# A change to a kernel

A Trainium2 kernel in Tile for eight cores. Each change is traced through the code before it is run; then its result is given, and at the end why.

## The inputs

From the reference program:

~~~python
kernel_name = 'mk_prb_d1_jaxref_r8_70d9e1'
~~~

The reference program's inputs, by name, type and shape, before any split over the cores:

~~~text
L0_attn_hidden_states: bfloat16 [1, 2048, 256]
L0_attn_Wq: bfloat16 [256, 256]
L0_attn_bq: bfloat16 [256]
L0_attn_Wk: bfloat16 [256, 256]
L0_attn_bk: bfloat16 [256]
L0_attn_Wv: bfloat16 [256, 256]
L0_attn_bv: bfloat16 [256]
L0_attn_Wo: bfloat16 [256, 256]
L0_attn_bo: bfloat16 [256]
L0_ffn_router_w: bfloat16 [8, 256]
L0_ffn_gate_w: bfloat16 [8, 176, 256]
L0_ffn_up_w: bfloat16 [8, 176, 256]
L0_ffn_down_w: bfloat16 [8, 256, 176]
~~~

## The kernel

This version passes the check below.

~~~python
import math
import numpy as np
import concourse.bass as bass
import concourse.tile as tile
from concourse import mybir
BF = mybir.dt.bfloat16
F32 = mybir.dt.float32
ACT = mybir.ActivationFunctionType
ALU = mybir.AluOpType
AX = mybir.AxisListType
N_CORES = 8
SEQ, HID, HEADS, HD = 2048, 256, 16, 16
E, I = 8, 176
IC = I // 2
START = math.ceil(0.1 * SEQ)
RECENT = math.ceil(0.25 * SEQ)
TOK = SEQ // N_CORES
SLOT0 = 2
SLOTS = [2, 3, 4, 5, 6, 7]
NKEY = {s: 128 for s in SLOTS}
NKEY[7] = START - 128
FRAC = 0.4375
SPAN = 304.0
GROUP = [list(range(N_CORES))]
EW = 2 * 2 * I + 2 * HID
BUDGET = {2: (0, 4), 3: (3, 3), 4: (3, 3), 5: (0, 4), 6: (3, 3), 7: (3, 3), 8: (0, 4), 9: (4, 4), 10: (4, 4), 11: (4, 11)}
CON = 128 + 128 + E + 2 + 4
def input_shard_spec():
    cores = ("core_a", "core_b", "hbm")
    return {
        "L0_ffn_gate_w": (cores, None, None),
        "L0_ffn_up_w": (cores, None, None),
        "L0_ffn_down_w": (cores, None, None),
    }
def _tables():
    import ml_dtypes
    theta = 1.0 / 10000.0 ** (np.arange(0, HD, 2, dtype=np.float32) / HD)
    d = np.arange(HD)
    sign = np.where(d % 2 == 0, 1.0, -1.0)
    tab = np.zeros((N_CORES, 128, 3, 2, HD), np.float32)
    p = np.arange(128)
    for r in range(N_CORES):
        for t, tok in enumerate((((r + 10) % 16) * 128 + p, r * TOK + 2 * p, r * TOK + 2 * p + 1)):
            ang = tok.astype(np.float32)[:, None] * theta[d // 2][None, :]
            tab[r, :, t, 0] = np.cos(ang)
            tab[r, :, t, 1] = np.sin(ang) * sign
    con = np.zeros((128, CON), np.float32)
    con[:, :128] = np.eye(128)
    for j in range(4):
        con[32 * j:32 * j + 16, 128 + 32 * j + 16] = -FRAC
        con[32 * j:32 * j + 16, 128 + 32 * j + 17] = -(1.0 - FRAC)
    con[:, 256:256 + E] = np.arange(E)
    row = np.arange(128) % 32
    con[:, 256 + E] = np.where(row == 17, SPAN, 0.0)
    con[:, 257 + E] = np.where(row == 17, 0.0, 3e38)
    return tab.astype(ml_dtypes.bfloat16), con.astype(ml_dtypes.bfloat16)
def kernel(tc: tile.TileContext, ins: dict, outs: list) -> None:
    nc = tc.nc
    x = ins["L0_attn_hidden_states"][0]
    out = outs[0][0]
    tab_np, con_np = _tables()
    tab_d = nc.inline_tensor(tab_np, name="rope")
    con_d = nc.inline_tensor(con_np, name="consts")
    def flat(ap):
        return ap.rearrange("p a b -> p (a b)")
    eng = mybir.EngineType
    with (
        tc.manual_schedule(engines={eng.PE, eng.Activation, eng.DVE, eng.Pool}),
        tc.sbuf_pool(name="big", bufs=1) as sb,
        tc.sbuf_pool(name="work", bufs=2) as wk,
        tc.sbuf_pool(name="pp", bufs=6) as pp,
        tc.psum_pool(name="ps", bufs=3) as ps,
        tc.psum_pool(name="po", bufs=1) as po,
        tc.psum_pool(name="pm", bufs=1) as pm,
    ):
        def spsum(shape, dt, nm):
            return ps.tile(shape, dt, tag="s", name=nm)
        def mpsum(shape, dt, nm):
            return pm.tile(shape, dt, tag="m", name=nm)
        nc.scalar.preload_act_table_set("natural_log_exp_and_others")
        con = sb.tile([128, CON], BF, name="con")
        xs = sb.tile([128, 3, HID], BF, name="xs")
        tab = sb.tile([128, 3, 2, HD], BF, name="tab")
        w_k = sb.tile([128, 2, HID], BF, name="w_k")
        w_q = sb.tile([128, 2, HID], BF, name="w_q")
        w_v = sb.tile([128, 2, HID], BF, name="w_v")
        w_o = sb.tile([128, 2, HID], BF, name="w_o")
        brow = sb.tile([1, 4, HID], BF, name="brow")
        rw = sb.tile([E, HID], BF, name="rw")
        wg = sb.tile([IC, 2, HID], BF, name="wg")
        wu = sb.tile([IC, 2, HID], BF, name="wu")
        wd = sb.tile([128, 2, I], BF, name="wd")
        def wload(eng, dst, nm):
            eng.dma_start(out=dst[:], in_=ins[nm][:, :].rearrange("(t p) d -> p t d", p=128))
        def bload(eng, i, nm):
            eng.dma_start(out=brow[:, i, :], in_=ins[nm][None, :])
        pid = nc.sync.partition_id()
        nc.scalar.dma_start(out=con[:], in_=con_d[:, :])
        wload(nc.scalar, w_k, "L0_attn_Wk")
        kblk = (pid + 10) & 15
        nc.sync.dma_start(out=xs[:, 0, :], in_=x[bass.ds(kblk * 128, 128), :])
        nc.sync.dma_start(out=xs[:, 1:3, :], in_=x[bass.ds(pid * TOK, TOK), :].rearrange("(p t) d -> p t d", t=2))
        nc.sync.dma_start(out=tab[:], in_=tab_d[bass.ds(pid, 1), :, :, :, :].rearrange("o p a b c -> (o p) a b c"))
        wload(nc.sync, w_q, "L0_attn_Wq")
        wload(nc.gpsimd, w_v, "L0_attn_Wv")
        bload(nc.gpsimd, 0, "L0_attn_bk")
        bload(nc.gpsimd, 1, "L0_attn_bq")
        bload(nc.gpsimd, 2, "L0_attn_bv")
        nc.sync.dma_start(out=wg[:], in_=ins["L0_ffn_gate_w"][0].rearrange("(c p) d -> p c d", p=IC))
        nc.sync.dma_start(out=wu[:], in_=ins["L0_ffn_up_w"][0].rearrange("(c p) d -> p c d", p=IC))
        nc.sync.dma_start(out=wd[:], in_=ins["L0_ffn_down_w"][0].rearrange("(c p) i -> p c i", p=128))
        nc.gpsimd.dma_start(out=rw[:], in_=ins["L0_ffn_router_w"][:, :])
        bload(nc.gpsimd, 3, "L0_attn_bo")
        wload(nc.sync, w_o, "L0_attn_Wo")
        ident = con[:, 0:128]
        maskc = con[:, 128:256]
        eps = sb.tile([128, 1], F32, name="eps")
        nc.vector.memset(eps[:], 1e-5)
        ones = sb.tile([128, 128], BF, name="ones")
        nc.vector.memset(ones[:], 1.0)
        kpad = sb.tile([128, HEADS, 32], BF, name="kpad")
        nc.vector.memset(kpad[:], 0.0)
        nc.vector.memset(kpad[:, :, 16:18], 1.0)
        qpad = sb.tile([128, 2, HEADS, 32], BF, name="qpad")
        nc.vector.memset(qpad[:], 0.0)
        ew = sb.tile([128, EW], BF, name="ew")
        nc.vector.memset(ew[:, 4 * I:], 0.0)
        vx = sb.tile([128, HEADS, 32], BF, name="vx")
        nc.gpsimd.memset(vx[:], 1.0)
        wop = sb.tile([128, 2, HEADS, 32], BF, name="wop")
        scr = sb.tile([1, 8], BF, name="scr")
        st = sb.tile([128, 3, 6], F32, name="st")
        mv = sb.tile([128, 3, 2], F32, name="mv")
        lnv = sb.tile([128, 3], F32, name="lnv")
        rstd = sb.tile([128, 3], F32, name="rstd")
        xn = sb.tile([128, 3, HID], BF, name="xn")
        def stats(t):
            nc.vector.bn_stats(out=st[:, t, :], in_=xs[:, t, :])
        def aggr(t):
            nc.vector.bn_aggr(out=mv[:, t, :], in_=st[:, t, :])
        def rs(t0, t1):
            nc.scalar.activation(lnv[:, t0:t1], mv[:, t0:t1, 1], ACT.Ln, bias=eps[:])
            nc.scalar.activation(rstd[:, t0:t1], lnv[:, t0:t1], ACT.Exp, scale=-0.5)
        def norm(t):
            nc.vector.tensor_scalar(
                out=xn[:, t, :], in0=xs[:, t, :], scalar1=mv[:, t, 0:1], scalar2=rstd[:, t:t + 1],
                op0=ALU.subtract, op1=ALU.mult,
            )
        def wT_ps(w, nm):
            p = spsum([128, 2, HID], BF, nm + "_ps")
            for hc in range(2):
                for et in range(2):
                    nc.tensor.transpose(p[:, hc, et * 128:(et + 1) * 128], w[:, et, hc * 128:(hc + 1) * 128], ident)
            return p
        def tok_T(srcs, nm):
            n = len(srcs)
            p = spsum([128, 2, n, 128], BF, nm + "_ps")
            for hc in range(2):
                for k, s in enumerate(srcs):
                    nc.tensor.transpose(p[:, hc, k, :], s[:, hc * 128:(hc + 1) * 128], ident)
            t = sb.tile([128, 2, n, 128], BF, name=nm)
            nc.scalar.copy(t[:], p[:])
            return t
        def bias(dst, b):
            nc.tensor.matmul(dst, lhsT=ones[0:1, :], rhs=brow[0:1, b, :], start=True, stop=False)
        def project(dst, xt, t, w):
            for hc in range(2):
                nc.tensor.matmul(dst, lhsT=xt[:, hc, t, :], rhs=w[:, hc, :], start=False, stop=hc == 1)
        def rope_mul(src, t0, k, nm):
            t = sb.tile([128, HEADS, HD], BF, name=nm)
            nc.vector.tensor_tensor(
                out=t[:], in0=src.rearrange("p (h d) -> p h d", d=HD),
                in1=tab[:, t0, k, :][:, None, :].broadcast_to([128, HEADS, HD]), op=ALU.mult,
            )
            return t
        def rope_add(dst, tt):
            u, v, o = (z.rearrange("p h (d two) -> p h d two", two=2) for z in (tt[0][:], tt[1][:], dst))
            for b in range(2):
                nc.vector.tensor_add(o[:, :, :, b], u[:, :, :, b], v[:, :, :, 1 - b])
        wkT = sb.tile([128, 2, HID], BF, name="wkT")
        wqT = sb.tile([128, 2, HID], BF, name="wqT")
        wvT = sb.tile([128, 2, HID], BF, name="wvT")
        rT = sb.tile([128, 2, E], BF, name="rT")
        xrT = sb.tile([128, 2, 2, 128], BF, name="xrT")
        wk_ps = wT_ps(w_k, "wk")
        nc.scalar.copy(wkT[:], wk_ps[:])
        stats(0)
        aggr(0)
        rs(0, 1)
        wv_ps = wT_ps(w_v, "wv")
        nc.scalar.copy(wvT[:], wv_ps[:])
        kps = po.tile([128, 2 * HID], F32, tag="o", name="kps")[:, 0:HID]
        bias(kps, 0)
        wq_ps = wT_ps(w_q, "wq")
        stats(1)
        stats(2)
        norm(0)
        aggr(1)
        aggr(2)
        rs(1, 3)
        xkT = tok_T([xn[:, 0, :]], "xkT")
        xrp = mpsum([128, 2, 2, 128], BF, "xrp")
        for hc in range(2):
            for t in range(2):
                nc.tensor.transpose(xrp[:, hc, t, :], xs[:, 1 + t, hc * 128:(hc + 1) * 128], ident)
        project(kps, xkT, 0, wkT)
        nc.vector.tensor_copy(wqT[:], wq_ps[:])
        norm(1)
        norm(2)
        nc.scalar.copy(xrT[:], xrp[:])
        xqT = tok_T([xn[:, t, :] for t in (1, 2)], "xqT")
        qps = [spsum([128, HID], F32, "qps0")]
        bias(qps[0][:], 1)
        vps = mpsum([128, HID], F32, "vps")
        bias(vps[:], 2)
        project(vps[:], xkT, 0, wvT)
        rope_add(kpad[:, :, 0:HD], [rope_mul(kps, 0, k, f"kr{k}") for k in range(2)])
        project(qps[0][:], xqT, 0, wqT)
        nc.scalar.copy(vx[:, :, 0:HD], vps[:].rearrange("p (h d) -> p h d", d=HD))
        ktp = spsum([128, 4, 128], BF, "ktp")
        for m in range(4):
            nc.tensor.transpose(ktp[:, m, :], kpad[:, 4 * m:4 * m + 4, :], ident)
        kown = sb.tile([128, 4, 128], BF, name="kown")
        nc.scalar.copy(kown[:], ktp[:])
        qps.append(spsum([128, HID], F32, "qps1"))
        bias(qps[1][:], 1)
        project(qps[1][:], xqT, 1, wqT)
        rtp = mpsum([128, 2, E], BF, "rtp")
        for hc in range(2):
            nc.tensor.transpose(rtp[:, hc, :], rw[:, hc * 128:(hc + 1) * 128], con[0:E, 0:E])
        nc.scalar.copy(rT[:], rtp[:])
        rope_add(qpad[:, 0, :, 0:HD], [rope_mul(qps[0][:], 1, k, f"qr0{k}") for k in range(2)])
        sown = sb.tile([128, 8], BF, name="sown")
        nc.vector.tensor_reduce(out=sown[:, 0:4], in_=kown[:], axis=AX.X, op=ALU.max)
        nc.vector.tensor_reduce(out=sown[:, 4:8], in_=kown[:], axis=AX.X, op=ALU.min)
        rope_add(qpad[:, 1, :, 0:HD], [rope_mul(qps[1][:], 2, k, f"qr1{k}") for k in range(2)])
        gup = spsum([128, 2, 2 * I], BF, "gup")
        for hc in range(2):
            for k, w in enumerate((wg, wu)):
                for ic in range(2):
                    nc.tensor.transpose(
                        gup[:, hc, k * I + ic * IC:k * I + (ic + 1) * IC],
                        w[:, ic, hc * 128:(hc + 1) * 128], con[0:IC, 0:IC],
                    )
        nc.scalar.copy(ew[:, 0:4 * I].rearrange("p (c f) -> p c f", c=2), gup[:])
        lgp = mpsum([128, 3, E], F32, "lgp")
        for t in range(2):
            for hc in range(2):
                nc.tensor.matmul(lgp[:, t, :], lhsT=xrT[:, hc, t, :], rhs=rT[:, hc, :], start=hc == 0, stop=hc == 1)
        for hc in range(2):
            nc.tensor.matmul(lgp[:, 2, :], lhsT=ones[:], rhs=rT[:, hc, :], start=hc == 0, stop=hc == 1)
        dnp = spsum([IC, 2, HID], BF, "dnp")
        for hc in range(2):
            for ic in range(2):
                nc.tensor.transpose(dnp[:, ic, hc * 128:(hc + 1) * 128], wd[:, hc, ic * IC:(ic + 1) * IC], ident)
        nc.scalar.copy(ew[0:IC, 4 * I:EW].rearrange("p (c f) -> p c f", c=2), dnp[:])
        qT01 = spsum([128, 2, TOK], F32, "qT01")
        qT23 = po.tile([128, 2, TOK], F32, tag="o", name="qT23")
        qT = [qT01[:, 0, :], qT01[:, 1, :], qT23[:, 0, :], qT23[:, 1, :]]
        q0 = [sb.tile([128, TOK], BF, name=f"q0{m}") for m in range(4)]
        qn = [sb.tile([128, TOK], BF, name=f"qn{m}") for m in range(4)]
        for m in range(4):
            for t in range(2):
                nc.tensor.matmul(
                    qT[m][:, t * 128:(t + 1) * 128], lhsT=qpad[:, t, 4 * m:4 * m + 4, :], rhs=ident,
                    start=t == 0 and m % 2 == 0, stop=False, skip_group_check=True,
                )
        for m in range(4):
            nc.scalar.copy(q0[m][:], qT[m])
            nc.scalar.activation(qn[m][:], qT[m], ACT.Relu, scale=-1.0)
        cs = sb.tile([128, E], F32, name="cs")
        lg = sb.tile([128, 2, E], F32, name="lg")
        top = sb.tile([128, 2, 8], F32, name="top")
        idx = sb.tile([128, 2, 8], mybir.dt.uint32, name="idx")
        idxf = sb.tile([128, 2], F32, name="idxf")
        oh = sb.tile([128, 2, E], BF, name="oh")
        dd = sb.tile([128, 2], F32, name="dd")
        wt = sb.tile([128, 2], F32, name="wt")
        ohT = sb.tile([8, 2, 128], BF, name="ohT")
        mask_d = nc.dram_tensor("mask_d", [E, TOK], BF)
        mk = sb.tile([128, E, TOK], BF, name="mk")
        def router_top():
            nc.vector.tensor_scalar_mul(cs[:], lgp[:, 2, :], -1.0)
            for t in range(2):
                nc.vector.scalar_tensor_tensor(
                    out=lg[:, t, :], in0=cs[:], scalar=mv[:, 1 + t, 0:1], in1=lgp[:, t, :], op0=ALU.mult, op1=ALU.add
                )
            for t in range(2):
                nc.vector.max(out=top[:, t, :], in_=lg[:, t, :])
            for t in range(2):
                nc.vector.max_index(out=idx[:, t, :], in_max=top[:, t, :], in_values=lg[:, t, :])
        def router_onehot():
            nc.vector.tensor_copy(idxf[:], idx[:, :, 0])
            for t in range(2):
                nc.vector.tensor_scalar(
                    out=oh[:, t, :], in0=con[:, 256:256 + E], scalar1=idxf[:, t:t + 1], scalar2=None, op0=ALU.is_equal
                )
            ohp = mpsum([8, 2, 128], BF, "ohp")
            for t in range(2):
                nc.tensor.transpose(ohp[:, t, :], oh[:, t, :], ident)
            return ohp
        def router_mask(ohp):
            nc.vector.tensor_copy(ohT[:], ohp[:])
            nc.sync.dma_start(out=mask_d[:, :], in_=flat(ohT[:]))
            nc.sync.dma_start(out=mk[:], in_=mask_d[:, :][None, :, :].broadcast_to([128, E, TOK]))
            nc.vector.tensor_sub(dd[:], top[:, :, 1], top[:, :, 0])
            nc.vector.tensor_mul(dd[:], dd[:], rstd[:, 1:3])
        def gathered(shape, nm):
            return sb.tile([128, N_CORES] + shape, BF, name=nm)
        kall = [gathered([256], f"kall{i}") for i in range(2)]
        vall = [gathered([256], f"vall{i}") for i in range(2)]
        sall = gathered([8], "sall")
        ewa = [gathered([2 * I], f"ewa{i}") for i in range(2)]
        ewd = gathered([2 * HID], "ewd")
        parts = [
            (kall[0], flat(kown[:, 0:2, :])), (sall, sown[:]), (vall[0], flat(vx[:, 0:8, :])),
            (ewa[0], ew[:, 0:2 * I]), (ewa[1], ew[:, 2 * I:4 * I]), (kall[1], flat(kown[:, 2:4, :])), (vall[1], flat(vx[:, 8:16, :])),
            (ewd, ew[:, 4 * I:]),
        ]
        kst = sb.tile([128, 2, 4], F32, name="kst")
        kd = [sb.tile([128, 2, 128], BF, name=f"kd{m}") for m in range(4)]
        def shift_key(m):
            for k in range(2):
                nc.vector.tensor_scalar_mul(kd[m][:, k, :], maskc, kst[:, k, m:m + 1])
        def shift_mm(m):
            for k, src in enumerate((q0, qn)):
                nc.tensor.matmul(
                    qT[m], lhsT=kd[m][:, k, :], rhs=src[m][:], start=False, stop=k == 1, skip_group_check=True
                )
        def shift_out(m):
            nc.vector.tensor_scalar(
                out=qa[m][:], in0=qT[m], scalar1=con[:, 256 + E:257 + E], scalar2=con[:, 257 + E:258 + E],
                op0=ALU.add, op1=ALU.min,
            )
        otile = {}
        obuf = [sb.tile([128, TOK], BF, name=f"ob{m}") for m in range(4)]
        obT = [sb.tile([128, 8, 32], BF, name=f"obT{k}") for k in range(2)]
        for t in obT:
            nc.gpsimd.memset(t[:], 0.0)
        lmin = sb.tile([128, 4], F32, name="lmin")
        PAIRS = ((2, 3), (4, 5), (6, 7))
        def scores(m, pair, order=(2, 3, 0, 1)):
            s = [spsum([128, 2, 2, TOK], F32, "sc") for _ in range(2)]
            for ci, c in enumerate(pair):
                for j in order:
                    nc.tensor.matmul(
                        s[j // 2][:, j % 2, ci, :],
                        lhsT=kall[m // 2][32 * j:32 * j + 32, c, (m % 2) * 128:(m % 2 + 1) * 128],
                        rhs=qa[m][32 * j:32 * j + 32, :], start=ci == 0, stop=ci == 1, tile_position=(32 * j, 0),
                        skip_group_check=True,
                    )
            return s
        def exps(s, mid=None):
            p = []
            for k in range(2):
                t = pp.tile([128, 2, 2, TOK], BF, name="p")
                nc.scalar.activation(
                    t[:].rearrange("p a b c -> p (a b c)"), s[k][:].rearrange("p a b c -> p (a b c)"), ACT.Exp, scale=0.25
                )
                p.append(t)
                if k == 0 and mid is not None:
                    mid()
            return p
        def new_o(m):
            otile[m] = po.tile([128, 2 * TOK], F32, tag="o", name="o")
        def pv(m, pair, p):
            if m not in otile:
                new_o(m)
            o = otile[m][:, 0:TOK]
            for ci, c in enumerate(pair):
                n = NKEY[c]
                for j in range(4):
                    h = 4 * (m % 2) + j
                    nc.tensor.matmul(
                        o[32 * j:32 * j + 32, :], lhsT=vall[m // 2][0:n, c, 32 * h:32 * h + 32],
                        rhs=p[j // 2][0:n, j % 2, ci, :],
                        start=c == SLOTS[0], stop=c == SLOTS[-1], tile_position=(0, 32 * j), skip_group_check=True,
                    )
        def finish_half(m):
            ot = wk.tile([128, 8, 32], F32, name="ot")
            nc.vector.transpose(ot[:].rearrange("p a b -> p (a b)"), otile[m][:, 0:TOK])
            rl = wk.tile([128, 8], F32, name="rl")
            nc.vector.tensor_scalar_max(rl[:], ot[:, :, 16], 1e-35)
            nc.vector.tensor_reduce(out=lmin[:, m:m + 1], in_=rl[:], axis=AX.X, op=ALU.min)
            nc.vector.reciprocal(rl[:], rl[:])
            nc.vector.tensor_tensor(
                out=obT[m % 2][:, :, 0:HD], in0=ot[:, :, 0:HD], in1=rl[:, :, None].broadcast_to([128, 8, HD]), op=ALU.mult)
            nc.vector.transpose(obuf[m][:], flat(obT[m % 2][:]))
        woT = sb.tile([128, 4, HID], BF, name="woT")
        xm = [sb.tile([128, 2, TOK], BF, name=f"xm{e}") for e in range(E)]
        actT = sb.tile([128, 2, TOK], BF, name="actT")
        nc.gpsimd.memset(actT[:], 0.0)
        am = [[sb.tile([128, 2, 128], BF, name=f"am{t}{e}") for e in range(E)] for t in range(2)]
        gsb = [sb.tile([128, 2, I], F32, name=f"gsb{t}") for t in range(2)]
        sgs = [sb.tile([128, I], F32, name=f"sg{t}") for t in range(2)]
        act = [sb.tile([128, I], BF, name=f"act{t}") for t in range(2)]
        gu = {}
        def wo_T():
            wop_ps = mpsum([128, 4, HID], BF, "wop_ps")
            for m in range(4):
                for et in range(2):
                    nc.tensor.transpose(wop_ps[:, m, et * 128:(et + 1) * 128], wop[:, et, 4 * m:4 * m + 4, :], ident)
            nc.vector.tensor_copy(woT[:], wop_ps[:])
        def top_weight():
            nc.scalar.activation(wt[:], dd[:], ACT.Exp)
            nc.vector.tensor_scalar_add(wt[:], wt[:], 1.0)
            nc.vector.reciprocal(wt[:], wt[:])
        def mask_x():
            for e in range(E):
                nc.vector.tensor_tensor(
                    out=xm[e][:], in0=xqT[:].rearrange("p c t k -> p c (t k)"),
                    in1=mk[:, e, :][:, None, :].broadcast_to([128, 2, TOK]), op=ALU.mult,
                )
        def mask_a(t):
            for e in range(E):
                nc.vector.tensor_tensor(
                    out=am[t][e][:], in0=actT[:, :, t * 128:(t + 1) * 128],
                    in1=mk[:, e, t * 128:(t + 1) * 128][:, None, :].broadcast_to([128, 2, 128]), op=ALU.mult)
        def gate_up(t, e, hc):
            if e == 0 and hc == 0:
                gu[t] = mpsum([128, 2, I], F32, "gu")
            nc.tensor.matmul(
                flat(gu[t][:]), lhsT=xm[e][:, hc, t * 128:(t + 1) * 128],
                rhs=ewa[hc][:, e, :],
                start=e == 0 and hc == 0, stop=e == E - 1 and hc == 1,
            )
            if e == E - 1 and hc == 1:
                nc.vector.tensor_copy(gsb[t][:], gu[t][:])
        def silu(t):
            sg = sgs[t]
            nc.scalar.activation(sg[:], gsb[t][:, 0, :], ACT.Exp, scale=-1.0)
            nc.vector.tensor_scalar_add(sg[:], sg[:], 1.0)
            nc.vector.reciprocal(sg[:], sg[:])
            nc.vector.scalar_tensor_tensor(
                out=gsb[t][:, 0, :], in0=gsb[t][:, 0, :], scalar=wt[:, t:t + 1], in1=sg[:], op0=ALU.mult, op1=ALU.mult)
            nc.vector.tensor_mul(act[t][:], gsb[t][:, 1, :], gsb[t][:, 0, :])
        def act_T(t, m):
            new_o(m)
            ap = otile[m][0:IC, TOK:2 * TOK].bitcast(BF)[:, 0:256].rearrange("p (c k) -> p c k", c=2)
            for ic in range(2):
                nc.tensor.transpose(ap[:, ic, :], act[t][:, ic * IC:(ic + 1) * IC], ident)
            nc.vector.tensor_copy(actT[0:IC, :, t * 128:(t + 1) * 128], ap)
            mask_a(t)
        def y_mm(t, lhsT, rhs, start=False):
            nc.tensor.matmul(gu["y"][:, t, :], lhsT=lhsT, rhs=rhs, start=start, stop=False, skip_group_check=True)
        def y_bias():
            gu["y"] = mpsum([128, 2, HID], F32, "y")
            for t in range(2):
                y_mm(t, ones[0:1, :], brow[0:1, 3, :], start=t == 0)
        def down(t, e, ic):
            y_mm(t, am[t][e][:, ic, :], ewd[:, e, ic * HID:(ic + 1) * HID])
        def wo(m):
            for t in range(2):
                y_mm(t, obuf[m][:, t * 128:(t + 1) * 128], woT[:, m, :])
        ei = [(e, k) for e in range(E) for k in range(2)]
        fill = [lambda t=t, e=e, k=k: gate_up(t, e, k) for t in range(2) for e, k in ei]
        fill += [lambda t=t, e=e, k=k: down(t, e, k) for t in range(2) for e, k in ei]
        fill += [lambda m=m: wo(m) for m in range(3)]
        def run_fill(n):
            for _ in range(min(n, len(fill))):
                fill.pop(0)()
        qa = [sb.tile([128, TOK], BF, name=f"qa{m}") for m in range(4)]
        units = [(m, pair) for m in range(4) for pair in PAIRS]
        with tc.collective(replica_groups=GROUP, shared_outs=[d[:] for d, _ in parts], sems=len(parts)) as cc:
            def send(k):
                dst, src = parts[k]
                return cc.remote_dma_broadcast_einops(dst[:], src, remote_sem=cc.sems[k], repeat="R p f -> S p R f")
            def receive(k):
                cc.wait_inc(cc.sems[k], incs[k], acquire=[parts[k][0][:]])
            incs = [send(k) for k in range(4)]
            nc.gpsimd.memset(wop[:], 0.0)
            nc.gpsimd.tensor_copy(wop[:, :, :, 0:HD], w_o[:].rearrange("p c (h d) -> p c h d", d=HD))
            for k in range(3):
                receive(k)
            nc.vector.tensor_reduce(
                out=kst[:, 0, :], in_=sall[:, SLOT0:, 0:4].rearrange("p r m -> p m r"), axis=AX.X, op=ALU.max)
            nc.vector.tensor_reduce(
                out=kst[:, 1, :], in_=sall[:, SLOT0:, 4:8].rearrange("p r m -> p m r"), axis=AX.X, op=ALU.min)
            nc.vector.tensor_sub(kst[:, 1, :], kst[:, 0, :], kst[:, 1, :])
            shift_key(0)
            shift_mm(0)
            router_top()
            shift_out(0)
            s = scores(*units[0], order=(0, 1, 2, 3))
            router_mask(router_onehot())
            nc.gpsimd.tensor_copy(scr[0:1, :], ohT[0:1, 1, 120:])
            incs.append(send(4))
            nc.gpsimd.tensor_copy(scr[:], mk[0:1, E - 1, TOK - 8:])
            incs += [send(k) for k in range(5, len(parts))]
            for k in range(3, len(parts)):
                receive(k)
        for m in (1, 2, 3):
            shift_key(m)
        for m in (1, 2, 3):
            shift_mm(m)
        for m in (1, 2, 3):
            shift_out(m)
        for u, (m, pair) in enumerate(units):
            before, after = BUDGET.get(u, (0, 0))
            p = exps(s, {5: lambda: silu(0), 8: lambda: silu(1)}.get(u))
            if u == 2:
                top_weight()
                mask_x()
            if u == 8:
                y_bias()
            run_fill(before)
            if u + 1 < len(units):
                s = scores(*units[u + 1])
            if u == 1:
                wo_T()
            run_fill(after)
            if u == 6:
                act_T(0, m)
            if u == 9:
                act_T(1, m)
            pv(m, pair, p)
            if pair == PAIRS[-1]:
                finish_half(m)
        run_fill(len(fill))
        res = sb.tile([128, 2, HID], BF, name="res")
        allr = [sb.tile([128, N_CORES, HID], BF, name=f"allr{t}") for t in range(2)]
        y = gu["y"]
        wo(3)
        for t in range(2):
            nc.vector.tensor_add(res[:, t, :], y[:, t, :], xs[:, 1 + t, :])
        with tc.collective(replica_groups=GROUP, shared_outs=[a[:] for a in allr], sems=2) as cc:
            incs = [
                cc.remote_dma_broadcast_einops(allr[t][:], res[:, t, :], remote_sem=cc.sems[t], repeat="R p f -> S p R f")
                for t in range(2)
            ]
            for t in range(2):
                cc.wait_inc(cc.sems[t], incs[t], acquire=[allr[t][:]])
                nc.gpsimd.memset(scr[0:1, t:t + 1], 0.0)
        o4 = out.rearrange("(r p t) d -> p r t d", p=128, t=2)
        for t in range(2):
            nc.sync.dma_start(out=o4[:, :, t, :], in_=allr[t][:])
~~~

## The check

Each version is built for the chip and then run in the instruction-level simulator with its race detector on. The run must end, and the outputs must be finite and agree with the reference within bounds. A version can fail by a data race, a semaphore race, a deadlock, NaN or inf, wrong values, a read of memory that it has not written, or a refusal by the build. The simulator fills memory that was never written with NaN and refuses most reads of bytes that still belong to an earlier tile. Tile gives a tile its slot at its first write; tiles of one tag take their slots in the order in which the code first writes them, while other ready work may be reordered; a deadlock over slots is found when the kernel is built. The race detector takes semaphore waits and drains, with what follows from them, as order. Queue order serves between TensorE's matmuls and transposes, except in the row-tile case below; on another engine it does not order a compute instruction's write after an earlier compute instruction's read, whatever the distance. It also counts as data races, when nothing orders them, two engines on one PSUM bank and 32-partition quadrant, reads included; two matmuls from different row tiles of one tiling mode into one bank and quadrant; and two Pool instructions in which different Q7 cores both read or both write the same 16 partitions, the cores being counted from each operand's start partition. A wait on an engine's compute instruction covers its earlier compute instructions. Most reads of SBUF or PSUM bytes last written under another tensor's name are refused, padding included.

## Change 1, to the kernel above

~~~diff
--- before.py
+++ after.py
@@ -102,7 +102,6 @@
         nc.sync.dma_start(out=xs[:, 1:3, :], in_=x[bass.ds(pid * TOK, TOK), :].rearrange("(p t) d -> p t d", t=2))
         nc.sync.dma_start(out=tab[:], in_=tab_d[bass.ds(pid, 1), :, :, :, :].rearrange("o p a b c -> (o p) a b c"))
         wload(nc.sync, w_q, "L0_attn_Wq")
-        wload(nc.gpsimd, w_v, "L0_attn_Wv")
         bload(nc.gpsimd, 0, "L0_attn_bk")
         bload(nc.gpsimd, 1, "L0_attn_bq")
         bload(nc.gpsimd, 2, "L0_attn_bv")
@@ -110,6 +109,7 @@
         nc.sync.dma_start(out=wu[:], in_=ins["L0_ffn_up_w"][0].rearrange("(c p) d -> p c d", p=IC))
         nc.sync.dma_start(out=wd[:], in_=ins["L0_ffn_down_w"][0].rearrange("(c p) i -> p c i", p=128))
         nc.gpsimd.dma_start(out=rw[:], in_=ins["L0_ffn_router_w"][:, :])
+        wload(nc.gpsimd, w_v, "L0_attn_Wv")
         bload(nc.gpsimd, 3, "L0_attn_bo")
         wload(nc.sync, w_o, "L0_attn_Wo")
         ident = con[:, 0:128]
@@ -180,94 +180,7 @@
         wkT = sb.tile([128, 2, HID], BF, name="wkT")
         wqT = sb.tile([128, 2, HID], BF, name="wqT")
         wvT = sb.tile([128, 2, HID], BF, name="wvT")
-        rT = sb.tile([128, 2, E], BF, name="rT")
-        xrT = sb.tile([128, 2, 2, 128], BF, name="xrT")
-        wk_ps = wT_ps(w_k, "wk")
-        nc.scalar.copy(wkT[:], wk_ps[:])
-        stats(0)
-        aggr(0)
-        rs(0, 1)
-        wv_ps = wT_ps(w_v, "wv")
-        nc.scalar.copy(wvT[:], wv_ps[:])
-        kps = po.tile([128, 2 * HID], F32, tag="o", name="kps")[:, 0:HID]
-        bias(kps, 0)
-        wq_ps = wT_ps(w_q, "wq")
-        stats(1)
-        stats(2)
-        norm(0)
-        aggr(1)
-        aggr(2)
-        rs(1, 3)
-        xkT = tok_T([xn[:, 0, :]], "xkT")
-        xrp = mpsum([128, 2, 2, 128], BF, "xrp")
-        for hc in range(2):
-            for t in range(2):
-                nc.tensor.transpose(xrp[:, hc, t, :], xs[:, 1 + t, hc * 128:(hc + 1) * 128], ident)
-        project(kps, xkT, 0, wkT)
-        nc.vector.tensor_copy(wqT[:], wq_ps[:])
-        norm(1)
-        norm(2)
-        nc.scalar.copy(xrT[:], xrp[:])
-        xqT = tok_T([xn[:, t, :] for t in (1, 2)], "xqT")
-        qps = [spsum([128, HID], F32, "qps0")]
-        bias(qps[0][:], 1)
-        vps = mpsum([128, HID], F32, "vps")
-        bias(vps[:], 2)
-        project(vps[:], xkT, 0, wvT)
-        rope_add(kpad[:, :, 0:HD], [rope_mul(kps, 0, k, f"kr{k}") for k in range(2)])
-        project(qps[0][:], xqT, 0, wqT)
-        nc.scalar.copy(vx[:, :, 0:HD], vps[:].rearrange("p (h d) -> p h d", d=HD))
-        ktp = spsum([128, 4, 128], BF, "ktp")
-        for m in range(4):
-            nc.tensor.transpose(ktp[:, m, :], kpad[:, 4 * m:4 * m + 4, :], ident)
-        kown = sb.tile([128, 4, 128], BF, name="kown")
-        nc.scalar.copy(kown[:], ktp[:])
-        qps.append(spsum([128, HID], F32, "qps1"))
-        bias(qps[1][:], 1)
-        project(qps[1][:], xqT, 1, wqT)
-        rtp = mpsum([128, 2, E], BF, "rtp")
-        for hc in range(2):
-            nc.tensor.transpose(rtp[:, hc, :], rw[:, hc * 128:(hc + 1) * 128], con[0:E, 0:E])
-        nc.scalar.copy(rT[:], rtp[:])
-        rope_add(qpad[:, 0, :, 0:HD], [rope_mul(qps[0][:], 1, k, f"qr0{k}") for k in range(2)])
-        sown = sb.tile([128, 8], BF, name="sown")
-        nc.vector.tensor_reduce(out=sown[:, 0:4], in_=kown[:], axis=AX.X, op=ALU.max)
-        nc.vector.tensor_reduce(out=sown[:, 4:8], in_=kown[:], axis=AX.X, op=ALU.min)
-        rope_add(qpad[:, 1, :, 0:HD], [rope_mul(qps[1][:], 2, k, f"qr1{k}") for k in range(2)])
-        gup = spsum([128, 2, 2 * I], BF, "gup")
-        for hc in range(2):
-            for k, w in enumerate((wg, wu)):
-                for ic in range(2):
-                    nc.tensor.transpose(
-                        gup[:, hc, k * I + ic * IC:k * I + (ic + 1) * IC],
-                        w[:, ic, hc * 128:(hc + 1) * 128], con[0:IC, 0:IC],
-                    )
-        nc.scalar.copy(ew[:, 0:4 * I].rearrange("p (c f) -> p c f", c=2), gup[:])
-        lgp = mpsum([128, 3, E], F32, "lgp")
-        for t in range(2):
-            for hc in range(2):
-                nc.tensor.matmul(lgp[:, t, :], lhsT=xrT[:, hc, t, :], rhs=rT[:, hc, :], start=hc == 0, stop=hc == 1)
-        for hc in range(2):
-            nc.tensor.matmul(lgp[:, 2, :], lhsT=ones[:], rhs=rT[:, hc, :], start=hc == 0, stop=hc == 1)
-        dnp = spsum([IC, 2, HID], BF, "dnp")
-        for hc in range(2):
-            for ic in range(2):
-                nc.tensor.transpose(dnp[:, ic, hc * 128:(hc + 1) * 128], wd[:, hc, ic * IC:(ic + 1) * IC], ident)
-        nc.scalar.copy(ew[0:IC, 4 * I:EW].rearrange("p (c f) -> p c f", c=2), dnp[:])
-        qT01 = spsum([128, 2, TOK], F32, "qT01")
-        qT23 = po.tile([128, 2, TOK], F32, tag="o", name="qT23")
-        qT = [qT01[:, 0, :], qT01[:, 1, :], qT23[:, 0, :], qT23[:, 1, :]]
-        q0 = [sb.tile([128, TOK], BF, name=f"q0{m}") for m in range(4)]
-        qn = [sb.tile([128, TOK], BF, name=f"qn{m}") for m in range(4)]
-        for m in range(4):
-            for t in range(2):
-                nc.tensor.matmul(
-                    qT[m][:, t * 128:(t + 1) * 128], lhsT=qpad[:, t, 4 * m:4 * m + 4, :], rhs=ident,
-                    start=t == 0 and m % 2 == 0, stop=False, skip_group_check=True,
-                )
-        for m in range(4):
-            nc.scalar.copy(q0[m][:], qT[m])
-            nc.scalar.activation(qn[m][:], qT[m], ACT.Relu, scale=-1.0)
+        xrr = sb.tile([128, 2, TOK + E], BF, name="xrr")
         cs = sb.tile([128, E], F32, name="cs")
         lg = sb.tile([128, 2, E], F32, name="lg")
         top = sb.tile([128, 2, 8], F32, name="top")
@@ -290,21 +203,107 @@
             for t in range(2):
                 nc.vector.max_index(out=idx[:, t, :], in_max=top[:, t, :], in_values=lg[:, t, :])
         def router_onehot():
-            nc.vector.tensor_copy(idxf[:], idx[:, :, 0])
-            for t in range(2):
-                nc.vector.tensor_scalar(
+            nc.gpsimd.tensor_copy(idxf[:], idx[:, :, 0])
+            for t in range(2):
+                nc.gpsimd.tensor_scalar(
                     out=oh[:, t, :], in0=con[:, 256:256 + E], scalar1=idxf[:, t:t + 1], scalar2=None, op0=ALU.is_equal
                 )
+        def router_mask():
             ohp = mpsum([8, 2, 128], BF, "ohp")
             for t in range(2):
                 nc.tensor.transpose(ohp[:, t, :], oh[:, t, :], ident)
-            return ohp
-        def router_mask(ohp):
-            nc.vector.tensor_copy(ohT[:], ohp[:])
+            nc.scalar.copy(ohT[:], ohp[:])
             nc.sync.dma_start(out=mask_d[:, :], in_=flat(ohT[:]))
             nc.sync.dma_start(out=mk[:], in_=mask_d[:, :][None, :, :].broadcast_to([128, E, TOK]))
-            nc.vector.tensor_sub(dd[:], top[:, :, 1], top[:, :, 0])
-            nc.vector.tensor_mul(dd[:], dd[:], rstd[:, 1:3])
+        wk_ps = wT_ps(w_k, "wk")
+        stats(0)
+        aggr(0)
+        rs(0, 1)
+        nc.scalar.copy(wkT[:], wk_ps[:])
+        kps = po.tile([128, 2 * HID], F32, tag="o", name="kps")[:, 0:HID]
+        bias(kps, 0)
+        stats(1)
+        stats(2)
+        norm(0)
+        aggr(1)
+        aggr(2)
+        rs(1, 3)
+        wq_ps = wT_ps(w_q, "wq")
+        xkT = tok_T([xn[:, 0, :]], "xkT")
+        nc.vector.tensor_copy(wqT[:], wq_ps[:])
+        norm(1)
+        norm(2)
+        xrp = mpsum([128, 2, TOK + E], BF, "xrp")
+        for hc in range(2):
+            for t in range(2):
+                nc.tensor.transpose(
+                    xrp[:, hc, t * 128:(t + 1) * 128], xs[:, 1 + t, hc * 128:(hc + 1) * 128], ident)
+            nc.tensor.transpose(xrp[:, hc, TOK:], rw[:, hc * 128:(hc + 1) * 128], con[0:E, 0:E])
+        nc.scalar.copy(xrr[:], xrp[:])
+        project(kps, xkT, 0, wkT)
+        xqT = tok_T([xn[:, t, :] for t in (1, 2)], "xqT")
+        qps = [spsum([128, HID], F32, "qps0")]
+        bias(qps[0][:], 1)
+        wv_ps = wT_ps(w_v, "wv")
+        nc.scalar.copy(wvT[:], wv_ps[:])
+        vlp = mpsum([128, 2 * HID], F32, "vlp")
+        vps = vlp[:, 0:HID]
+        lgp = vlp[:, HID:HID + 3 * E].rearrange("p (t e) -> p t e", e=E)
+        bias(vps, 2)
+        for t in range(3):
+            for hc in range(2):
+                nc.tensor.matmul(
+                    lgp[:, t, :], lhsT=xrr[:, hc, t * 128:(t + 1) * 128] if t < 2 else ones[:], rhs=xrr[:, hc, TOK:],
+                    start=False, stop=hc == 1, skip_group_check=True,
+                )
+        rope_add(kpad[:, :, 0:HD], [rope_mul(kps, 0, k, f"kr{k}") for k in range(2)])
+        router_top()
+        router_onehot()
+        project(qps[0][:], xqT, 0, wqT)
+        ktp = spsum([128, 4, 128], BF, "ktp")
+        for m in range(4):
+            nc.tensor.transpose(ktp[:, m, :], kpad[:, 4 * m:4 * m + 4, :], ident)
+        kown = sb.tile([128, 4, 128], BF, name="kown")
+        nc.scalar.copy(kown[:], ktp[:])
+        qps.append(spsum([128, HID], F32, "qps1"))
+        bias(qps[1][:], 1)
+        project(qps[1][:], xqT, 1, wqT)
+        project(vps, xkT, 0, wvT)
+        nc.scalar.copy(vx[:, :, 0:HD], vps.rearrange("p (h d) -> p h d", d=HD))
+        rope_add(qpad[:, 0, :, 0:HD], [rope_mul(qps[0][:], 1, k, f"qr0{k}") for k in range(2)])
+        router_mask()
+        sown = sb.tile([128, 8], BF, name="sown")
+        nc.vector.tensor_reduce(out=sown[:, 0:4], in_=kown[:], axis=AX.X, op=ALU.max)
+        gup = spsum([128, 2, 2 * I], BF, "gup")
+        for hc in range(2):
+            for k, w in enumerate((wg, wu)):
+                for ic in range(2):
+                    nc.tensor.transpose(
+                        gup[:, hc, k * I + ic * IC:k * I + (ic + 1) * IC],
+                        w[:, ic, hc * 128:(hc + 1) * 128], con[0:IC, 0:IC],
+                    )
+        nc.scalar.copy(ew[:, 0:4 * I].rearrange("p (c f) -> p c f", c=2), gup[:])
+        dnp = spsum([IC, 2, HID], BF, "dnp")
+        for hc in range(2):
+            for ic in range(2):
+                nc.tensor.transpose(dnp[:, ic, hc * 128:(hc + 1) * 128], wd[:, hc, ic * IC:(ic + 1) * IC], ident)
+        nc.scalar.copy(ew[0:IC, 4 * I:EW].rearrange("p (c f) -> p c f", c=2), dnp[:])
+        q0 = [sb.tile([128, TOK], BF, name=f"q0{m}") for m in range(4)]
+        qn = [sb.tile([128, TOK], BF, name=f"qn{m}") for m in range(4)]
+        def q_T(qT):
+            for t in range(2):
+                for m in range(4):
+                    nc.tensor.matmul(
+                        qT[m][:, t * 128:(t + 1) * 128], lhsT=qpad[:, t, 4 * m:4 * m + 4, :], rhs=ident,
+                        start=t == 0 and m % 2 == 0, stop=False, skip_group_check=True,
+                    )
+            for m in range(4):
+                nc.scalar.copy(q0[m][:], qT[m])
+                if m == 0:
+                    nc.vector.tensor_scalar(
+                        out=qn[0][:], in0=qT[0], scalar1=-1.0, scalar2=0.0, op0=ALU.mult, op1=ALU.max)
+                    continue
+                nc.scalar.activation(qn[m][:], qT[m], ACT.Relu, scale=-1.0)
         def gathered(shape, nm):
             return sb.tile([128, N_CORES] + shape, BF, name=nm)
         kall = [gathered([256], f"kall{i}") for i in range(2)]
@@ -402,6 +401,8 @@
                     nc.tensor.transpose(wop_ps[:, m, et * 128:(et + 1) * 128], wop[:, et, 4 * m:4 * m + 4, :], ident)
             nc.vector.tensor_copy(woT[:], wop_ps[:])
         def top_weight():
+            nc.vector.tensor_sub(dd[:], top[:, :, 1], top[:, :, 0])
+            nc.vector.tensor_mul(dd[:], dd[:], rstd[:, 1:3])
             nc.scalar.activation(wt[:], dd[:], ACT.Exp)
             nc.vector.tensor_scalar_add(wt[:], wt[:], 1.0)
             nc.vector.reciprocal(wt[:], wt[:])
@@ -467,39 +468,47 @@
                 return cc.remote_dma_broadcast_einops(dst[:], src, remote_sem=cc.sems[k], repeat="R p f -> S p R f")
             def receive(k):
                 cc.wait_inc(cc.sems[k], incs[k], acquire=[parts[k][0][:]])
-            incs = [send(k) for k in range(4)]
+            incs = [send(0)]
+            kfold = sb.tile([128, 4, 64], BF, name="kfold")
+            fold = kown
+            for w in (64, 32):
+                nc.gpsimd.tensor_tensor(
+                    out=kfold[:, :, 0:w], in0=fold[:, :, 0:w], in1=fold[:, :, w:2 * w], op=ALU.min)
+                fold = kfold
+            nc.vector.tensor_reduce(out=sown[:, 4:8], in_=kfold[:, :, 0:32], axis=AX.X, op=ALU.min)
+            rope_add(qpad[:, 1, :, 0:HD], [rope_mul(qps[1][:], 2, k, f"qr1{k}") for k in range(2)])
+            qT01 = spsum([128, 2, TOK], F32, "qT01")
+            qT23 = po.tile([128, 2, TOK], F32, tag="o", name="qT23")
+            qT = [qT01[:, 0, :], qT01[:, 1, :], qT23[:, 0, :], qT23[:, 1, :]]
+            q_T(qT)
+            incs += [send(1), send(2)]
             nc.gpsimd.memset(wop[:], 0.0)
             nc.gpsimd.tensor_copy(wop[:, :, :, 0:HD], w_o[:].rearrange("p c (h d) -> p c h d", d=HD))
-            for k in range(3):
+            nc.gpsimd.tensor_copy(scr[0:1, :], ohT[0:1, 1, 120:])
+            incs.append(send(3))
+            nc.gpsimd.tensor_copy(scr[:], mk[0:1, E - 1, TOK - 8:])
+            incs += [send(k) for k in range(4, len(parts))]
+            for k in range(len(parts)):
                 receive(k)
-            nc.vector.tensor_reduce(
-                out=kst[:, 0, :], in_=sall[:, SLOT0:, 0:4].rearrange("p r m -> p m r"), axis=AX.X, op=ALU.max)
-            nc.vector.tensor_reduce(
-                out=kst[:, 1, :], in_=sall[:, SLOT0:, 4:8].rearrange("p r m -> p m r"), axis=AX.X, op=ALU.min)
-            nc.vector.tensor_sub(kst[:, 1, :], kst[:, 0, :], kst[:, 1, :])
-            shift_key(0)
-            shift_mm(0)
-            router_top()
-            shift_out(0)
-            s = scores(*units[0], order=(0, 1, 2, 3))
-            router_mask(router_onehot())
-            nc.gpsimd.tensor_copy(scr[0:1, :], ohT[0:1, 1, 120:])
-            incs.append(send(4))
-            nc.gpsimd.tensor_copy(scr[:], mk[0:1, E - 1, TOK - 8:])
-            incs += [send(k) for k in range(5, len(parts))]
-            for k in range(3, len(parts)):
-                receive(k)
-        for m in (1, 2, 3):
+        nc.vector.tensor_reduce(
+            out=kst[:, 0, :], in_=sall[:, SLOT0:, 0:4].rearrange("p r m -> p m r"), axis=AX.X, op=ALU.max)
+        nc.vector.tensor_reduce(
+            out=kst[:, 1, :], in_=sall[:, SLOT0:, 4:8].rearrange("p r m -> p m r"), axis=AX.X, op=ALU.min)
+        nc.vector.tensor_sub(kst[:, 1, :], kst[:, 0, :], kst[:, 1, :])
+        for m in range(4):
             shift_key(m)
+        shift_mm(0)
+        shift_out(0)
+        s = scores(*units[0], order=(0, 1, 2, 3))
         for m in (1, 2, 3):
             shift_mm(m)
         for m in (1, 2, 3):
             shift_out(m)
+        top_weight()
         for u, (m, pair) in enumerate(units):
             before, after = BUDGET.get(u, (0, 0))
             p = exps(s, {5: lambda: silu(0), 8: lambda: silu(1)}.get(u))
             if u == 2:
-                top_weight()
                 mask_x()
             if u == 8:
                 y_bias()
~~~

### Trace

1. Hunks in order.
 - The `w_v` load moves later on the gpsimd queue.
 - `rT`, `xrT`, `rtp` and the separate `lgp` tile go. `xrr` [128,2,264] bf16 joins them, filled from one PSUM tile `xrp` (tag "m").
 - `router_onehot` moves to Pool; `router_mask` makes `ohp` and copies it on ScalarE.
 - `vlp` (tag "m", one bank) holds `vps` in columns 0-255 and `lgp` in 256-279.
 - The prologue is reordered. `q_T` swaps its loops and puts `qn[0]` on VectorE.
 - The `dd` lines move into `top_weight`.
 - In the collective: `kfold` on Pool, the last rope, `qT01`/`qT23`, sends regrouped, all receives at the end; `kst`, the shifts and the first scores follow it.

2. Names. `wvT` is filled from `wv_ps` before `project(vps, xkT, 0, wvT)`. `xrr` is filled by `nc.scalar.copy(xrr[:], xrp[:])` before the logits. For each hc, `xrp` gets 128+128+8 columns, so all 264 are written, and its 2·264·2 = 1056 bytes fit a bank. Transposed runs are 128 or 8 elements, even and 4-byte aligned. No remaining line uses `xrT` or `rT`. `qT` is bound before the closure `shift_mm` is called.

3. Do the logits with `start=False` add to stale data? `bias(vps, 2)` has `start=True` and M=128. By the Trainium skill's PSUM page, that clears the written bits of the whole bank on all four quadrants, then sets columns 0-255. For t=0, hc=0 finds columns 256-263 clear and overwrites; hc=1 adds. For t=1 and t=2 the columns are 264-271 and 272-279, with the same course. No later start or transpose touches the bank before `project(vps...)`, which finds bits 0-255 set and adds to the bias.

4. Is reading `lgp` while the `vps` group is open a fault? The logits ended with `stop=hc == 1` in disjoint columns, and `router_top` reads only those. The PSUM page allows a synchronised read in mid-group. VectorE reads the bank that TensorE writes next in `project(vps...)`; Tile serializes two engines on a bank of one tensor, so this is a wait. ScalarE then reads `vps` after that project. What the group check does with the mix is not printed; the logits carry `skip_group_check=True`, and the bias and project form one ordinary group over `vps`.

5. Slots of tag "s", three of them, in write order: wk 0, wq 1, xkT 2; xqT takes 0 after the `wkT` copy; qps0 takes 1 after the VectorE `wqT` copy; wv takes 2 after the xkT copy; ktp takes 0; qps1 takes 2 after the `wvT` copy; gup takes 0 after `kown`; dnp takes 1 after the two `qr0` products. `qT01` needs gup's copy or the `qr1` products, both emitted before it. The first two `sc` tiles take the other two slots. `shift_out(1)` later frees `qT01`, and it waits for nothing that needs a third `sc`.

6. Tag "m", one slot: xrp, vlp, ohp, wop_ps, then `gu` twice and `y`. vlp waits for the `xrr` copy. ohp waits for `router_top` and the `vx` copy, both emitted earlier and independent of ohp. Tag "o": kps is freed by the `kr` products, then qT23, then the first `o` in `pv(0)` after `shift_out(3)`. No cycle arises.

7. Cross-engine order under manual scheduling. Pool: vx memset, one-hot (waits for `router_top`), other memsets, send 0 (waits for `kown`), folds, sends 1 and 2. VectorE reduces `kfold` after its max reduction, and the folds need only `kown`. ScalarE copies `vx` after the Pool memset and `ohT` after TensorE's transposes of `oh`. TensorE waits for `oh` before `gup`, and Pool does not need `gup` until send 3. All waits point backward.

8. Pool operands. `idx`, `idxf`, `con`, `oh`, `kown` and `kfold` are SBUF tensors starting at partition 0, so core k keeps partitions 16k to 16k+15 in each; no two cores share a partition block. The uint32 indices 0-7 convert exactly. The PSUM tile `ohp` is read by ScalarE, not Pool.

9. Fold by hand. w=64: `kfold[0:64]` = min of `kown` columns 0-63 and 64-127. w=32: out 0-31 from kfold 0-31 and 32-63; output and first input are the same bytes element by element, and the second input is disjoint. The reduction over 32 columns then gives the minimum over 128 keys; minimum in bf16 is exact. Tile's tracking orders fold two after fold one, and VectorE after both. Send 0 and the folds both only read `kown`.

10. `q_T`. t=0,m=0 starts qT01; m=1 overwrites clear columns 256-383; m=2 starts qT23; m=3 is like m=1. At t=1 no start occurs, and columns 128-255 of each half are clear, so overwritten. Values match the old order. `qn[0]` = max(-x, 0) equals Relu(-x).

11. Does VectorE's `qn[0]` read collide with ScalarE's reads of qT01? ScalarE copies `q0[0]`, VectorE reads the same bank, then ScalarE copies `q0[1]`. Read with read does collide on the chip. Tile's bank tracker serializes any same-bank pair of two engines within a tensor, reads included by that wording. The chain ScalarE, VectorE, ScalarE agrees with each queue's order, so it cannot lock.

12. Semaphores. `incs` grows as 0; 1,2; 3; 4 to 7, so index k still pairs with `cc.sems[k]`, and each of the eight is received once. `sown[:, 0:4]` and `sown[:, 4:8]` are written before send 1. `kst` and the scores read gathered tiles after every receive with its acquire.

13. `top_weight` now runs before unit 0: `top` and `rstd` exist, and `dd` is written before ScalarE's Exp. `silu(0)` at u=5 reads `wt` later. The mask load still precedes `mask_x` at u=2 through `mk`.

14. Weighing: no fault was reached. The riskiest new access is VectorE's and ScalarE's shared reading of `qT01`, closed by the bank serialization around `if m == 0:`; next is the shared `vlp` bank, closed by the bias's `start=True` being the only clear. The forecast is a pass, with a remaining doubt over the group check on `vlp`.

Verdict before the run: it passes the check (chance of passing: 77 in 100).

### Result

The version was refused by the build.

~~~text
AssertionError: tensor_tensor on nc.gpsimd: min with in0 dt.bfloat16, in1 dt.bfloat16 and out dt.bfloat16 has no Pool-engine datapath: with a floating-point out the Pool engine runs only pow, or add, subtract and mult on floating-point inputs (neuron-cc: NCC_IBIR766 "the Pool engine only supports pow/add/subtract/mult for float TensorTensor", or NCC_IXCG966 / NCC_IXCG083 when in0 is a 32- or 64-bit integer); use nc.vector.tensor_tensor
~~~

## Trying a fix

The message names a `min` on `nc.gpsimd` with in0, in1 and out all bfloat16; for a floating-point out, Pool's tensor_tensor has only pow, add, subtract and mult. The added loop `for w in (64, 32):` issues `nc.gpsimd.tensor_tensor(` with `op=ALU.min` on `kown` and `kfold`, both declared `BF`. The first pass, w=64, already meets the refusal, and w=32 would meet it too, since both run the one printed call. The inputs hold rotated keys, so an integer view would not keep their order. One repair is to put both folds on an engine with a min, while keeping the fold and the 32-column reduction. VectorE reads and writes these SBUF tiles and already runs the reduction that follows. No other printed tensor_tensor is issued on Pool.

~~~diff
--- before.py
+++ after.py
@@ -473,5 +473,5 @@
             fold = kown
             for w in (64, 32):
-                nc.gpsimd.tensor_tensor(
+                nc.vector.tensor_tensor(
                     out=kfold[:, :, 0:w], in0=fold[:, :, 0:w], in1=fold[:, :, w:2 * w], op=ALU.min)
                 fold = kfold
~~~

VectorE takes a bfloat16 min, so both folds should build. They follow the max reduction and precede the min reduction in its queue and need only `kown`, so no wait turns back; the second fold's output coincides with its first input and is disjoint from its second. No tile is added. The refusal stopped the build early, so a later fault may be hidden: the logits' reads beside the open `vps` group in `vlp` are the main doubt. Chance of passing: 76 in 100.

The patched version passed the check.

The run confirms that with both folds on VectorE the version builds and passes; the patched version was not run on a chip. The doubt over the open `vps` group in `vlp` did not come true. The patch removes the refused instruction and adds no wait beyond what the data need. It gives up the folds' place on Pool. Another place to mend is the reduction: `nc.vector.tensor_reduce` over all of `kown[:]`, as before change 1, needs no fold.

## Why change 1 failed

The rule that decides the case comes from the message: on Pool, a `tensor_tensor` needs an operation that the engine has for the input and output types; the message names no shape, partition or wait. Before change 1 these lines were safe because the minimum was taken by one VectorE `tensor_reduce` straight from `kown`, and Pool took no part in it.

On a chip. The build refuses this version, so no program exists and nothing reaches a chip.

The trace in hindsight. Step 8 stopped short. It set out to check the Pool operands, named `kown` and `kfold`, and tested memory, start partition, core ownership and index conversion, but never asked whether Pool has the operation `op=ALU.min` on bfloat16. Step 9 then ran both fold trips and argued that the minimum is exact, taking the instruction's legality for granted.

The printed code showed the combination in full: the engine `nc.gpsimd`, the operation, and `BF` on both tensors. The starting kernel has no Pool `tensor_tensor` at all; there Pool's compute instructions are only memsets and copies, beside the DMA loads and sends, so the call was a new kind of instruction for that engine. The Trainium skill's page "GPSIMD Engine Reference" describes `TENSOR_TENSOR` on Pool with adds and advises VectorE for elementwise add, mul and max. That was reason to question a Pool minimum; the rule that refuses it is supplied by the message.

Step 14 ranked the `qT01` bank reads and the shared `vlp` bank as the main risks and left a doubt over the group check on `vlp`. None of these is what the message reports, and the patched version keeps them all, so the check accepts them.

To carry over. When a change moves elementwise work to Pool, check the operation together with the input and output types against what that engine runs: per the message, a floating-point `tensor_tensor` there may be pow, add, subtract or mult, and `min` is refused.
